# Attention ring schedule: a timed planner that places score, maxima and turn items after each exponent tile

A Trainium2 kernel in raw Bass, reviewed for correctness before it was run.

## The reference

~~~python
import numpy as np
import jax
import jax.numpy as jnp
def _softmax(x, axis=-1):
    return jax.nn.softmax(x, axis=axis)
def _gelu(x):
    return jax.nn.gelu(x, approximate=True)
def _silu(x):
    return jax.nn.silu(x)
def _sigmoid(x):
    return jax.nn.sigmoid(x)
def _layernorm(x, axis=-1, eps=1e-05):
    m = jnp.mean(x, axis=axis, keepdims=True)
    v = jnp.var(x, axis=axis, keepdims=True)
    return (x - m) / jnp.sqrt(v + eps)
def _scatter_add(tgt, idx, src, axis=0):
    return tgt.at[idx].add(src)
def _segment_sum(src, seg, n):
    return jax.ops.segment_sum(src, seg, n)
kernel_name = 'mk_hybrid_d1_jaxref_r4_00306e'
def setup_inputs(seed: int=0):
    np.random.seed(seed)
    _w = jnp.asarray
    def _L0_attn_a_setup():
        import jax, jax.numpy as jnp
        import numpy as np
        import math
        DIM = 256
        HEADS = 16
        HEAD_DIM = DIM // HEADS
        key = jax.random.key(seed)
        ks = jax.random.split(key, 7)
        b, n = (2, 512)
        scale = 1.0 / math.sqrt(DIM)
        x = jax.random.normal(ks[0], (b, n, DIM), dtype=jnp.float32)
        Wq = jax.random.normal(ks[1], (DIM, DIM), dtype=jnp.float32) * scale
        Wk = jax.random.normal(ks[2], (DIM, DIM), dtype=jnp.float32) * scale
        Wv = jax.random.normal(ks[3], (DIM, DIM), dtype=jnp.float32) * scale
        Wo = jax.random.normal(ks[4], (DIM, DIM), dtype=jnp.float32) * scale
        bo = jnp.zeros((DIM,), dtype=jnp.float32)
        denom_bias = jnp.zeros((1, HEADS, 1, 1), dtype=jnp.float32)
        return {'x': x, 'Wq': Wq, 'Wk': Wk, 'Wv': Wv, 'Wo': Wo, 'bo': bo, 'denom_bias': denom_bias}
    _L0_attn_a_in = _L0_attn_a_setup()
    def _L0_attn_b_setup():
        import jax, jax.numpy as jnp
        import numpy as np
        key = jax.random.key(seed)
        ks = jax.random.split(key, 5)
        B, S, D = (2, 512, 256)
        scale = 0.02
        return {'x': jax.random.normal(ks[0], (B, S, D), dtype=jnp.float32), 'q_proj_weight': jax.random.normal(ks[1], (D, D), dtype=jnp.float32) * scale, 'k_proj_weight': jax.random.normal(ks[2], (D, D), dtype=jnp.float32) * scale, 'v_proj_weight': jax.random.normal(ks[3], (D, D), dtype=jnp.float32) * scale, 'o_proj_weight': jax.random.normal(ks[4], (D, D), dtype=jnp.float32) * scale}
    _L0_attn_b_in = _L0_attn_b_setup()
    def _L0_ffn_setup():
        import jax, jax.numpy as jnp
        import numpy as np
        T, Z, D_DIM = (8, 512, 256)
        N_EXP, P_SLOT, H = (64, 32, 256)
        LN_EPS = 1e-05
        key = jax.random.key(seed)
        k = jax.random.split(key, 5)
        s = 0.02
        return {'x': jax.random.normal(k[0], (T, Z, D_DIM), dtype=jnp.float32), 'phi_w': jax.random.normal(k[1], (N_EXP * P_SLOT, D_DIM), dtype=jnp.float32) * s, 'phi_b': jax.random.normal(k[2], (N_EXP * P_SLOT,), dtype=jnp.float32) * s, 'expert_w': jax.random.normal(k[3], (N_EXP, D_DIM, H), dtype=jnp.float32) * s, 'expert_b': jax.random.normal(k[4], (N_EXP, H), dtype=jnp.float32) * s}
    _L0_ffn_in = _L0_ffn_setup()
    _d = {'L0_attn_a_x': _L0_attn_a_in['x'], 'L0_attn_a_Wq': _L0_attn_a_in['Wq'], 'L0_attn_a_Wk': _L0_attn_a_in['Wk'], 'L0_attn_a_Wv': _L0_attn_a_in['Wv'], 'L0_attn_a_Wo': _L0_attn_a_in['Wo'], 'L0_attn_a_bo': _L0_attn_a_in['bo'], 'L0_attn_a_denom_bias': _L0_attn_a_in['denom_bias'], 'L0_attn_b_q_proj_weight': _L0_attn_b_in['q_proj_weight'], 'L0_attn_b_k_proj_weight': _L0_attn_b_in['k_proj_weight'], 'L0_attn_b_v_proj_weight': _L0_attn_b_in['v_proj_weight'], 'L0_attn_b_o_proj_weight': _L0_attn_b_in['o_proj_weight'], 'L0_ffn_phi_w': _L0_ffn_in['phi_w'], 'L0_ffn_phi_b': _L0_ffn_in['phi_b'], 'L0_ffn_expert_w': _L0_ffn_in['expert_w'], 'L0_ffn_expert_b': _L0_ffn_in['expert_b']}
    _x0 = _d['L0_attn_a_x']
    _d['L0_attn_a_x'] = jax.random.normal(jax.random.fold_in(jax.random.key(seed), 1), (1, 4096, 256), dtype=_x0.dtype)
    del _x0
    return _d
def reference(L0_attn_a_x, L0_attn_a_Wq, L0_attn_a_Wk, L0_attn_a_Wv, L0_attn_a_Wo, L0_attn_a_bo, L0_attn_a_denom_bias, L0_attn_b_q_proj_weight, L0_attn_b_k_proj_weight, L0_attn_b_v_proj_weight, L0_attn_b_o_proj_weight, L0_ffn_phi_w, L0_ffn_phi_b, L0_ffn_expert_w, L0_ffn_expert_b):
    def _L0_attn_a_ref(x, Wq, Wk, Wv, Wo, bo, denom_bias):
        import jax, jax.numpy as jnp
        import numpy as np
        import math
        DIM = 256
        HEADS = 16
        HEAD_DIM = DIM // HEADS
        b, n, d = x.shape
        h, hd = (HEADS, HEAD_DIM)
        def split_heads(t):
            return t.reshape(b, n, h, hd).transpose(0, 2, 1, 3)
        q = split_heads(x @ Wq.T)
        k = split_heads(x @ Wk.T)
        v = split_heads(x @ Wv.T)
        sim = jnp.einsum('bhid,bhjd->bhij', q, k) / math.sqrt(hd)
        causal_mask = jnp.triu(jnp.ones((n, n), dtype=bool), k=1)
        neg = -jnp.finfo(sim.dtype).max
        sim = jnp.where(causal_mask, neg, sim)
        sim_max = jnp.max(sim, axis=-1, keepdims=True)
        exp_sim = jnp.exp(sim - sim_max)
        denom = jnp.sum(exp_sim, axis=-1, keepdims=True) + jnp.exp(denom_bias)
        attn = exp_sim / denom
        out = jnp.einsum('bhij,bhjd->bhid', attn, v)
        out = out.transpose(0, 2, 1, 3).reshape(b, n, d)
        return out @ Wo.T + bo
    def _L0_attn_b_ref(x, q_proj_weight, k_proj_weight, v_proj_weight, o_proj_weight):
        import jax, jax.numpy as jnp
        import numpy as np
        num_heads = 16
        B, S, d_in = x.shape
        d_k = q_proj_weight.shape[0]
        head_size = d_k // num_heads
        def split_heads(t):
            return t.reshape(B, S, num_heads, head_size).transpose(0, 2, 1, 3)
        q = split_heads(jnp.einsum('bsd,kd->bsk', x, q_proj_weight))
        k = split_heads(jnp.einsum('bsd,kd->bsk', x, k_proj_weight))
        v = split_heads(jnp.einsum('bsd,kd->bsk', x, v_proj_weight))
        scale = jnp.float32(head_size) ** (-0.5)
        scores = jnp.einsum('bhtc,bhkc->bhtk', q, k) * scale
        causal = jnp.tril(jnp.ones((S, S), dtype=bool))
        scores = jnp.where(causal, scores, -jnp.inf)
        attn = jax.nn.softmax(scores, axis=-1)
        out = jnp.einsum('bhtk,bhkc->bhtc', attn, v)
        out = out.transpose(0, 2, 1, 3).reshape(B, S, d_k)
        return jnp.einsum('bsv,dv->bsd', out, o_proj_weight)
    def _L0_ffn_ref(x, phi_w, phi_b, expert_w, expert_b):
        import jax, jax.numpy as jnp
        import numpy as np
        T, Z, D_DIM = (8, 512, 256)
        N_EXP, P_SLOT, H = (64, 32, 256)
        LN_EPS = 1e-05
        t, z, d = x.shape
        n = expert_w.shape[0]
        p = phi_w.shape[0] // n
        logits = (jnp.einsum('tzd,ed->tze', x, phi_w) + phi_b).reshape(t, z, n, p)
        D = jax.nn.softmax(logits, axis=3)
        C = jax.nn.softmax(logits, axis=2)
        X_tilde = jnp.einsum('tznp,tzd->npd', D, x)
        X_tilde = jnp.clip(X_tilde, -33000.0, 65000.0)
        mu = jnp.mean(X_tilde, axis=-1, keepdims=True)
        var = jnp.mean(jnp.square(X_tilde - mu), axis=-1, keepdims=True)
        X_tilde = (X_tilde - mu) * jax.lax.rsqrt(var + LN_EPS)
        X_tilde = jnp.tanh(X_tilde)
        Y_tilde = jnp.einsum('npd,ndH->npH', X_tilde, expert_w) + expert_b[:, None, :]
        Y = jnp.einsum('tznp,npH->tzH', C, Y_tilde)
        return Y
    x = L0_attn_a_x
    x = x + _L0_attn_a_ref(_layernorm(x, axis=-1), L0_attn_a_Wq, L0_attn_a_Wk, L0_attn_a_Wv, L0_attn_a_Wo, L0_attn_a_bo, L0_attn_a_denom_bias)
    x = x + _L0_ffn_ref(_layernorm(x, axis=-1), L0_ffn_phi_w, L0_ffn_phi_b, L0_ffn_expert_w, L0_ffn_expert_b)
    x = x + _L0_attn_b_ref(_layernorm(x, axis=-1), L0_attn_b_q_proj_weight, L0_attn_b_k_proj_weight, L0_attn_b_v_proj_weight, L0_attn_b_o_proj_weight)
    x = x + _L0_ffn_ref(_layernorm(x, axis=-1), L0_ffn_phi_w, L0_ffn_phi_b, L0_ffn_expert_w, L0_ffn_expert_b)
    return x
_drawn_inputs = setup_inputs
def setup_inputs(seed=0):
    import zlib
    import numpy as np
    out = dict(_drawn_inputs(seed))
    spreads = {'L0_attn_a_bo': (0.0, 0.1), 'L0_attn_a_denom_bias': (0.0, 2.0)}
    factors = {'L0_attn_b_q_proj_weight': 8.0, 'L0_attn_b_k_proj_weight': 8.0, 'L0_ffn_phi_b': 8.0}
    for name, (base, spread) in spreads.items():
        noise = np.random.default_rng([zlib.crc32(name.encode()), seed]).standard_normal(out[name].shape)
        drawn = base * np.exp(spread * noise) if base else spread * noise
        out[name] = jnp.asarray(drawn.astype(out[name].dtype))
    for name, factor in factors.items():
        out[name] = (out[name] * factor).astype(out[name].dtype)
    return out
~~~

## The kernel before

This version deadlocked:

~~~text
DeadlockException: Deadlock detected!
simulate(): machine quiescent with 31 timeline(s) still parked — deadlock:
  core 0 I-1134: parked on SemWait { wait: SyncWait { sync_type: semaphore, id: 107, ant_name: Some("a_att_ring_read"), wait_mode: sem_ge_imm, wait_value: Some(666), wait_reg: None }, receive_overhead_ns: 0 }
  core 0 I-14355: parked on SemWait { wait: SyncWait { sync_type: semaphore, id: 122, ant_name: Some("a_att_pv_done"), wait_mode: sem_ge_imm, wait_value: Some(111), wait_reg: None }, receive_overhead_ns: 4 }
  core 0 I-1510: parked on SemWait { wait: SyncWait { sync_type: semaphore, id: 108, ant_name: Some("a_att_m_full"), wait_mode: sem_ge_imm, wait_value: Some(17), wait_reg: None }, receive_overhead_ns: 8 }
  core 0 I-20016: parked on SemWait { wait: SyncWait { sync_type: semaphore, id: 106, ant_name: Some("a_att_ring_ready"), wait_mode: sem_ge_imm, wait_value: Some(662), wait_reg: None }, receive_overhead_ns: 7 }
  core 0 I-20018: parked on DeviceAcquire { device: Engine { engine: DVE, component: WAIT_STAGE }, role: OTHER, parts: DeviceParts { mask: 65535, mode: 0 } }
  core 0 I-20020: parked on DeviceAcquire { device: Engine { engine: DVE, component: WAIT_STAGE }, role: OTHER, parts: DeviceParts { mask: 65535, mode: 0 } }
  core 0 I-20022: parked on DeviceAcquire { device: Engine { engine: DVE, component: WAIT_STAGE }, role: OTHER, parts: DeviceParts { mask: 65535, mode: 0 } }
[cut]
~~~

Parts that the change does not touch are left out, as marked.

~~~python
from contextlib import ExitStack, contextmanager
import concourse.bass as bass
from concourse import mybir
F32 = mybir.dt.float32
BF16 = mybir.dt.bfloat16
F16 = mybir.dt.float16
U32 = mybir.dt.uint32
ALU = mybir.AluOpType
ACT = mybir.ActivationFunctionType
AX = mybir.AxisListType
P = 128
N, D = 4096, 256
T = N // P
DC = D // P
HEADS, HD = 16, 16
SCALE = float(HD) ** -0.5
EPS = 1e-5
NEG = -3.0e38
BANK = 512
ROWS = 3 * HD
ROWS_M = ROWS + 3
QK_TOP = 2.0 ** 12
QK_BOUND = 2.0 * D
M_SCALE = 2.0 ** -15
VW = HD + 1
G = N // BANK
KB = BANK // P
SLOTS, NE, PS = 2048, 64, 32
EB = SLOTS // P
XLN_SCALE = 256.0
D_SCALE = 2.0 ** 14
TOP = 2.0 ** 14
TERMS = tuple((i, j, c) for i, j in ((0, 0), (0, 1), (1, 0)) for c in range(DC))
# ... lines 34 to 36 left out
def phase_of(nc, tag):
    sems = []
    def sem(name):
        sems.append(nc.alloc_semaphore(f"{tag}_{name}"))
        return sems[-1]
    with ExitStack() as ctx:
        yield ctx, sem, lambda name, shape, dt=F32: ctx.enter_context(nc.sbuf_tensor(f"{tag}_{name}", shape, dt))
# ... lines 44 to 49 left out
class Scales:
# ... lines 51 to 54 left out
    def make(self, dve, flat, gathered_at, chain, gathered):
        dve.tensor_reduce(self.top[:, :], flat, AX.X, ALU.max).then_inc(chain, 1)
        dve.tensor_reduce(self.bottom[:, :], flat, AX.X, ALU.min).then_inc(chain, 1)
        dve.wait_ge(chain, 2)
        dve.scalar_tensor_tensor(self.largest[:, :], self.bottom[:, :], -1.0, self.top[:, :], ALU.mult, ALU.max).then_inc(chain, 1)
        dve.wait_ge(chain, 3)
        dve.tensor_copy(self.spread[:, :], self.largest[:, :].broadcast_to([P, P])).then_inc(chain, 1)
        dve.wait_ge(gathered, 1)
        dve.tensor_reduce(self.top[:, :], gathered_at, AX.X, ALU.max).then_inc(chain, 1)
        dve.wait_ge(chain, 5)
        dve.tensor_scalar(self.largest[:, :], self.top[:, :], 2.0 ** -60, 2.0 ** 120, ALU.max, ALU.min).then_inc(chain, 1)
        dve.wait_ge(chain, 6)
        dve.tensor_scalar(self.power[:, :].bitcast(U32), self.largest[:, :].bitcast(U32), 0x7F800000, None,
# ... lines 68 to 71 left out
        return 8
    def gather(self, pe, m, at, chain, gathered):
        pe.wait_ge(chain, 4)
        pe.matmul(at, self.spread[:, :], m.ident[:, :], start=True, stop=True).then_inc(gathered, 1)
    def cut(self, dve, flat, parts, done):
        dve.tensor_scalar(parts[:, 0, :], flat, self.scale[:, 0:1], None, ALU.mult).then_inc(done, 1)
        dve.wait_ge(done, 1)
        dve.scalar_tensor_tensor(parts[:, 1, :], flat, self.scale[:, 0:1], parts[:, 0, :],
                                 ALU.mult, ALU.subtract).then_inc(done, 1)
def load_and_cut(nc, m, ps, x_in, phi_in, pb_in, phi_parts, pb_parts, qk_weights):
    with phase_of(nc, "cut") as (ctx, sem, sb):
# ... lines 83 to 139 left out
        def _(dve):
# ... lines 141 to 150 left out
            dve.wait_ge(w_loaded, 64)
            dve.tensor_reduce(wtop[:, :], wqk[:, :, :], AX.X, ALU.max, apply_absolute_value=True).then_inc(w_chain, 1)
            dve.wait_ge(w_chain, 1)
            dve.tensor_copy(wspread[:, :, :], wtop[:, :].unsqueeze(2).broadcast_to([P, 4, P])).then_inc(w_chain, 1)
# ... lines 155 to 165 left out
            dve.wait_ge(w_gathered, 1)
            dve.tensor_reduce(wtop[:, :], ps[:, BANK:2 * BANK].rearrange("p (i n) -> p i n", i=4), AX.X, ALU.max).then_inc(w_chain, 1)
            dve.wait_ge(w_chain, 3)
            dve.tensor_scalar(wtop[:, :], wtop[:, :], 2.0 ** -60, 2.0 ** 60, ALU.max, ALU.min).then_inc(w_chain, 1)
            dve.wait_ge(w_chain, 4)
            dve.tensor_scalar(wpower[:, :].bitcast(U32), wtop[:, :].bitcast(U32), 0x7F800000, None,
# ... lines 172 to 180 left out
def transposed(nc, ps, tag, src, dst, after=None):
    jobs = [(tg, c) for tg in range(T // 4) for c in range(DC)]
    def pe_part(pe, ident, ready, filled, act_copied, dve_copied, cut=False):
        for i, (tg, c) in enumerate(jobs):
            ready(pe, 4 * tg + 4)
# ... lines 186 to 194 left out
    def copy_part(eng, copy, odd, filled, copied):
        for i, (tg, c) in enumerate(jobs):
            if i % 2 == odd:
                eng.wait_ge(filled, i + 1)
                copy(dst[:, c, tg * BANK:(tg + 1) * BANK], ps[:, (i % 4) * BANK:(i % 4 + 1) * BANK]).then_inc(copied, 1)
    return pe_part, copy_part
def layernorm(nc, m, ps, tag, xln, xlnT, by_token=None, loads=()):
    cut = by_token is not None
    GT = 4
    with phase_of(nc, tag) as (ctx, sem, sb):
# ... lines 205 to 214 left out
        def group(t, g):
            return t[:, GT * g:GT * (g + 1)]
        def part_of(part, i):
            tg, c = jobs[i]
            return xlnT[:, part, c, tg * BANK:(tg + 1) * BANK], ps[:, (i % 4) * BANK:(i % 4 + 1) * BANK]
        @block.sync
        def _(sp):
            for dst, src in loads:
                sp.dma_start(dst, src).then_inc(loaded, 16)
            if loads:
                sp.wait_ge(loaded, 16 * len(loads))
        @block.vector
        def _(dve):
# ... lines 228 to 239 left out
            def normalise(g):
                dve.wait_ge(sd_done, g + 1)
                dve.reciprocal(group(rs, g), group(sd, g)).then_inc(rs_done, 1)
                dve.wait_ge(rs_done, (1 + cut) * g + 1)
                if cut:
                    dve.tensor_scalar(group(rs, g), group(rs, g), XLN_SCALE, None, ALU.mult).then_inc(rs_done, 1)
                    dve.wait_ge(rs_done, 2 * g + 2)
# ... lines 247 to 249 left out
            def take(g):
                for i in range(DC * g, DC * (g + 1)):
                    if cut:
                        low_part(i)
                    elif i % 2 == 1:
# ... lines 255 to 257 left out
            GROUPS = T // GT
# ... lines 259 to 267 left out
        def _(act):
# ... lines 269 to 272 left out
            for g in range(T // GT):
                if g + 1 < T // GT:
                    root(g + 1)
                if cut:
                    act.wait_ge(normed, GT * (g + 1))
                    act.copy(by_token[:, GT * g:GT * (g + 1), 0, :], xln[:, GT * g:GT * (g + 1), :]).then_inc(token_high, 1)
                for i in range(DC * g, DC * (g + 1)):
                    dst, bank = (part_of(0, i) if cut else
                                 (xlnT[:, i % DC, g * BANK:(g + 1) * BANK], ps[:, (i % 4) * BANK:(i % 4 + 1) * BANK]))
                    if cut or i % 2 == 0:
                        act.wait_ge(filled, i + 1)
                        act.copy(dst, bank).then_inc(act_copied, 1)
        @block.gpsimd
        def _(pool):
            if cut:
                for g in range(T // GT):
                    pool.wait_ge(token_high, g + 1)
# ... lines 290 to 292 left out
        def _(pe):
            pe_part(pe, m.ident[:, :], lambda eng, n: eng.wait_ge(normed, n), filled, act_copied, dve_copied, cut)
def project_qkv(nc, m, ps, tag, xlnT, v, layer, wq, wk, wv, parts_q, parts_k):
    HALF = N // 2
    NB = HALF // BANK
    with phase_of(nc, tag) as (ctx, sem, sb):
        w = [sb(f"w{i}", [P, DC, D]) for i in range(3)]
        cut = sb("cut", [P, 2, 2, HALF], F16)
        w_loaded = [sem(f"w_loaded{i}") for i in range(3)]
        made = sem("made")
# ... lines 303 to 309 left out
        def _(sp):
            for i, wi in enumerate((wq, wk, wv)):
                sp.dma_start(w[i][:, :, :], wi.rearrange("(c p) o -> p c o", p=P)).then_inc(w_loaded[i], 16)
            for j, (i, oc, hf) in enumerate(jobs):
                sp.wait_ge(low, NB * (j + 1))
                dst = (parts_q, parts_k)[i]
                for part in range(2):
                    sp.dma_start(dst[part, oc * P:(oc + 1) * P, hf * HALF:(hf + 1) * HALF],
                                 cut[:, j % 2, part, :]).then_inc(stored[j % 2], 16)
            for s in stored:
                sp.wait_ge(s, 32 * len(jobs) // 2)
        @block.tensor
        def _(pe):
            n = 0
            for j, (i, oc, hf) in enumerate(jobs):
                if oc == 0 and hf == 0:
                    pe.wait_ge(w_loaded[i], 16)
                for b in range(NB):
# ... lines 328 to 342 left out
        def _(act):
            n = 0
            for j, (i, oc, hf) in enumerate(jobs):
                scale = m.qk_scale[:, 2 * layer + i:2 * layer + i + 1]
                wait(act, stored[j % 2], 32 * (j // 2))
                for b in range(NB):
                    act.wait_ge(made, n + 1)
                    act.activation(cut[:, j % 2, 0, b * BANK:(b + 1) * BANK], ps[:, (n % 4) * BANK:(n % 4 + 1) * BANK],
                                   ACT.Copy, scale=scale).then_inc(high, 1)
                    n += 1
            for t in range(T):
                act.wait_ge(v_made, t + 1)
                act.activation(v[:, t, :, 0:HD], ps[:, (4 + t % 4) * BANK:(4 + t % 4) * BANK + D].rearrange("p (h d) -> p h d", d=HD),
                               ACT.Copy).then_inc(v_kept, 1)
        @block.gpsimd
        def _(pool):
            pool.memset(v[:, :, :, HD:VW], 1.0)
        @block.vector
        def _(dve):
            n = 0
            for j, (i, oc, hf) in enumerate(jobs):
                scale = m.qk_scale[:, 2 * layer + i:2 * layer + i + 1]
                for b in range(NB):
                    dve.wait_ge(high, n + 1)
                    dve.scalar_tensor_tensor(cut[:, j % 2, 1, b * BANK:(b + 1) * BANK], ps[:, (n % 4) * BANK:(n % 4 + 1) * BANK],
                                             scale, cut[:, j % 2, 0, b * BANK:(b + 1) * BANK],
                                             ALU.mult, ALU.subtract).then_inc(low, 1)
                    n += 1
QUADS = HEADS // 4
UNITS = [(quad, g) for quad in range(QUADS) for g in (range(G) if quad % 2 == 0 else range(G - 1, -1, -1))]
STEPS = [(u, kb) for u, (quad, g) in enumerate(UNITS) for kb in range(KB * (g + 1))]
NU, NS = len(UNITS), len(STEPS)
FIRST_STEP = [STEPS.index((u, 0)) for u in range(NU)] + [NS]
WIDE = 2 * BANK
TURNED_HEADS = (1, 0, 3, 2)
PLAIN_HEADS = (0, 2, 1, 3)
PT_RING = 2
ST_RING = 3
DIAG_BEFORE = [sum(kb >= KB * UNITS[u][1] for u, kb in STEPS[:s]) for s in range(NS + 1)]
def step_width(s):
    u, kb = STEPS[s]
    return BANK - P * max(0, kb - KB * UNITS[u][1])
def is_diagonal(s):
    u, kb = STEPS[s]
    return kb >= KB * UNITS[u][1]
def score_stream():
    MAXIMA_BEHIND, MARGIN = 4, 5.0
    items, cost, due = [], [], []
    held = None
    for u, (quad, g) in enumerate(UNITS):
        chunks = [("S", u, h, t, c, min(WIDE, P * (KB * g + t + 1) - WIDE * c))
                  for t in range(KB) for c in range((KB * g + t) // (WIDE // P) + 1) for h in TURNED_HEADS]
        for i, what in enumerate(chunks):
            items.append(what)
            cost.append(0.065 + what[5] / 960)
            if held is not None and i == MAXIMA_BEHIND - 1:
                items.append(("M", held))
                cost.append(0.5)
                due.append(sum(cost) + MARGIN)
        held = u
    items.append(("M", held))
    cost.append(0.5)
    total = sum(cost)
    spent = [0.0]
    for s in range(NS):
        spent.append(spent[-1] + 4 * (0.05 + step_width(s) / 1200))
    starts = [spent[FIRST_STEP[u]] for u in range(NU)]
    lead = 0.0
    for _ in range(20):
        pace = (total - lead) / starts[NU - 1]
        lead = max(0.0, *(due[u] - pace * starts[u] for u in range(NU - 1)))
    upto, n, done = [], 0, 0.0
    for s in range(NS):
        while n < len(items) and (done + cost[n] <= lead + pace * spent[s] or s >= FIRST_STEP[NU - 1]):
            done += cost[n]
            n += 1
        upto.append(n)
    return items, upto
def ring_schedule():
    items, upto = score_stream()
    first, slots, n = items[:upto[0]], [], upto[0]
    turn_at = {FIRST_STEP[u + 1] + 2: u for u in range(NU)}
    for s in range(NS):
        now = items[n:upto[min(s + 1, NS - 1)]]
        n += len(now)
        if s in turn_at:
            now = now + [("T", turn_at[s])]
        slots.append([now[len(now) * i // 4:len(now) * (i + 1) // 4] for i in range(4)])
    last = [("T", u) for s, u in turn_at.items() if s >= NS]
    return first, slots, last
FIRST_ITEMS, SLOT_ITEMS, LAST_ITEMS = ring_schedule()
RING_ITEMS = FIRST_ITEMS + [what for step in SLOT_ITEMS for slot in step for what in slot] + LAST_ITEMS
ITEM_AT = {what: n for n, what in enumerate(RING_ITEMS)}
ITEM_STEP = {what: -1 for what in FIRST_ITEMS} | {what: s for s, step in enumerate(SLOT_ITEMS) for slot in step for what in slot}
LAST_SCORE = [max(n for n, what in enumerate(RING_ITEMS) if what[0] == "S" and what[1] == u) for u in range(NU)]
MAXIMA_AFTER = [ITEM_STEP[RING_ITEMS[LAST_SCORE[u]]] for u in range(NU)]
PLACED = 8
def attention(nc, m, ps, tag, layer, v, attn, parts_q, parts_k, denom_bias):
    with phase_of(nc, tag) as (ctx, sem, sb):
        q = [[sb(f"q{i}{j}", [P, N], F16) for j in range(2)] for i in range(2)]
        k = [[sb(f"k{i}{j}", [P, N], F16) for j in range(2)] for i in range(2)]
        pt = sb("pt", [P, PT_RING, 4, BANK])
        osb = sb("osb", [P, 2, BANK])
        dump = sb("dump", [P, 2, WIDE], BF16)
        mx = [sb(f"mx{i}", [P, 4, KB, G // 2]) for i in range(2)]
        mfull = [sb(f"mfull{i}", [P, 4, KB]) for i in range(2)]
        mscaled, mrest = sb("mscaled", [P, 4, KB]), sb("mrest", [P, 4, KB])
        m3 = [sb(f"m3_{i}", [P, 4, 3, KB], F16) for i in range(2)]
        mt = [sb(f"mt_{i}", [4 * 3 * KB, P], F16) for i in range(4)]
        minus = sb("minus", [3, N], F16)
        den, rden = sb("den", [P, KB, 4]), sb("rden", [P, KB, 4])
        dbias = sb("dbias", [P, HEADS])
        ST, RING = 0, ST_RING * BANK
        OUT = ps[:, 7 * BANK:8 * BANK]
        set_up = sem("set_up")
        db_loaded, db_ready = sem("db_loaded"), sem("db_ready")
        p_loaded = [sem("p_loaded0"), sem("p_loaded1")]
        minus_placed = sem("minus_placed")
        ring_ready, ring_read = sem("ring_ready"), sem("ring_read")
        m_full = sem("m_full")
        m_chain = sem("m_chain")
        m_cut = sem("m_cut")
        m_placed = [sem(f"m_placed{i}") for i in range(PLACED)]
        st_ready, pt_ready = sem("st_ready"), sem("pt_ready")
        masked = sem("masked")
        pv_done = sem("pv_done")
        o_copied = sem("o_copied")
        d_chain = sem("d_chain")
        block = ctx.enter_context(nc.Block())
        LOADS = 16 * 4 * 4
        def slot_of(n):
            return RING + (n % 2) * WIDE
        @block.sync
        def _(sp):
            def load(quad):
                loaded = p_loaded[quad % 2]
                for h in range(4):
                    r, rows = 64 * (h % 2), slice((4 * quad + h) * HD, (4 * quad + h + 1) * HD)
                    qt, kt = q[quad % 2][h // 2], k[quad % 2][h // 2]
                    sp.dma_start(qt[r:r + HD, :], parts_q[0, rows, :]).then_inc(loaded, 16)
                    sp.dma_start(kt[r:r + 2 * HD, :], parts_k[:, rows, :]).then_inc(loaded, 16)
                    sp.dma_start(qt[r + HD:r + 3 * HD, :], parts_q[:, rows, :]).then_inc(loaded, 16)
                    sp.dma_start(kt[r + 2 * HD:r + 3 * HD, :], parts_k[0, rows, :]).then_inc(loaded, 16)
            def place(u):
                quad, g = UNITS[u]
                sp.wait_ge(ring_read, ITEM_AT["M", u] + 1)
                for h in range(4):
                    r = 64 * (h % 2) + ROWS
                    sp.dma_start(q[quad % 2][h // 2][r:r + 3, g * BANK:(g + 1) * BANK],
                                 mt[u % 4][3 * KB * h:3 * KB * (h + 1), :]
                                 ).then_inc(m_placed[u % PLACED], 16)
            if denom_bias is not None:
                sp.dma_start(dbias[:, :], denom_bias.rearrange("a h b c -> (a b c) h").partition_broadcast(P)
                             ).then_inc(db_loaded, 16)
# ... lines 497 to 503 left out
            placed = 0
            for quad in range(2, QUADS):
                over = FIRST_STEP[G * (quad - 1)]
                while placed < NU and ITEM_STEP["M", placed] < over:
                    place(placed)
                    placed += 1
                sp.wait_ge(st_ready, 4 * over)
                load(quad)
            for u in range(placed, NU):
                place(u)
            for i, s in enumerate(m_placed):
                sp.wait_ge(s, 64 * (NU // PLACED))
        @block.gpsimd
        def _(pool):
            pool.memset(minus[:, :], -1.0 / M_SCALE).then_inc(set_up, 1)
            def cut_maxima(u):
# ... lines 520 to 532 left out
                pool.wait_ge(m_cut, u + 1)
            cut = 0
            for s in range(-1, NS):
                if s >= 0 and is_diagonal(s):
                    pool.wait_ge(pt_ready, 4 * s + 4)
                    block_p = pt[:, s % PT_RING, :, 0:P]
                    pool.affine_select(out=block_p, in_=block_p, pattern=[[0, 4], [1, P]], compare_op=ALU.is_ge,
                                       fill=0.0, base=0, channel_multiplier=-1).then_inc(masked, 1)
                while cut < NU and MAXIMA_AFTER[cut] <= s:
                    cut_maxima(cut)
                    cut += 1
        @block.tensor
        def _(pe):
            count = [0]
            def item(what):
                n = count[0]
                count[0] += 1
                at = slot_of(n)
                wait(pe, ring_read, n - 1)
                if what[0] == "T":
                    u = what[1]
                    pe.wait_ge(o_copied, u + 1)
                    for t in range(KB):
                        mm = pe.transpose(ps[:, at + t * P:at + (t + 1) * P], osb[:, u % 2, t * P:(t + 1) * P], m.ident[:, :])
                    mm.then_inc(ring_ready, 1)
                    return
                if what[0] == "M":
                    u = what[1]
                    pe.wait_ge(m_cut, u + 1)
                    pe.transpose(ps[0:4 * 3 * KB, at:at + P // 2].bitcast(F16), m3[u % 2][:, :, :, :].rearrange("p h a t -> p (h a t)"),
                                 m.identh[:, :]).then_inc(ring_ready, 1)
                    return
                _, u, h, t, c, width = what
                quad, g = UNITS[u]
                if t == 0 and c == 0 and h == TURNED_HEADS[0] and u % G == 0:
                    pe.wait_ge(p_loaded[quad % 2], LOADS * (quad // 2 + 1))
                r, t0 = 64 * (h % 2), (KB * g + t) * P
                qt, kt = q[quad % 2][h // 2], k[quad % 2][h // 2]
                for b in range(0, width, BANK):
                    w = min(BANK, width - b)
                    mm = pe.matmul(ps[:, at + b:at + b + w], qt[r:r + ROWS, t0:t0 + P],
                                   kt[r:r + ROWS, c * WIDE + b:c * WIDE + b + w], start=True, stop=True)
                mm.then_inc(ring_ready, 1)
            def scores_t(s, i):
                u, kb = STEPS[s]
                quad, g = UNITS[u]
                n, h, width = 4 * s + i, PLAIN_HEADS[i], step_width(s)
                r, at = 64 * (h % 2), ST + (n % ST_RING) * BANK
                if kb == 0 and i == 0:
                    pe.wait_ge(m_placed[u % PLACED], 64 * (u // PLACED + 1))
                wait(pe, pt_ready, n - ST_RING + 1)
                pe.matmul(ps[:, at:at + width], k[quad % 2][h // 2][r:r + ROWS_M, kb * P:(kb + 1) * P],
                          q[quad % 2][h // 2][r:r + ROWS_M, (g + 1) * BANK - width:(g + 1) * BANK],
                          start=True, stop=True).then_inc(st_ready, 1)
            def p_v(s):
                u, kb = STEPS[s]
                quad, g = UNITS[u]
                width = step_width(s)
                if is_diagonal(s):
                    pe.wait_ge(masked, DIAG_BEFORE[s + 1])
                else:
                    pe.wait_ge(pt_ready, 4 * s + 4)
                if kb == 0:
                    wait(pe, o_copied, u)
                for h in range(4):
                    mm = pe.matmul(OUT[32 * h:32 * h + VW, BANK - width:BANK], v[:, kb, 4 * quad + h, :],
                                   pt[:, s % PT_RING, h, 0:width], start=(kb == 0), stop=(kb == KB * (g + 1) - 1))
                mm.then_inc(pv_done, 1)
            for what in FIRST_ITEMS:
                item(what)
            pe.wait_ge(minus_placed, 16 * 8)
            pe.wait_ge(db_ready, 1)
            for s in range(NS):
                for i in range(4):
                    scores_t(s, i)
                    for what in SLOT_ITEMS[s][i]:
                        item(what)
                if s:
                    p_v(s - 1)
            p_v(NS - 1)
            for what in LAST_ITEMS:
                item(what)
        @block.scalar
        def _(act):
            unscale = act.alloc_register(f"{tag}_unscale")
            act.reg_load(unscale, m.qk_unscale[0:1, layer:layer + 1].bitcast(U32))
            def copy_out(u):
                act.wait_ge(pv_done, FIRST_STEP[u + 1])
                if u >= 2:
                    act.wait_ge(ring_ready, ITEM_AT["T", u - 2] + 1)
                act.activation(osb[:, u % 2, :], OUT, ACT.Copy).then_inc(o_copied, 1)
            if denom_bias is not None:
                act.wait_ge(db_loaded, 16)
                act.activation(dbias[:, :], dbias[:, :], ACT.Exp).then_inc(db_ready, 1)
            for s in range(NS):
                if s - 1 in FIRST_STEP[1:]:
                    copy_out(FIRST_STEP.index(s - 1) - 1)
                wait(act, pv_done, s - PT_RING + 1)
                for i in range(4):
                    n, width = 4 * s + i, step_width(s)
                    at = ST + (n % ST_RING) * BANK
                    act.wait_ge(st_ready, n + 1)
                    act.activation(pt[:, s % PT_RING, PLAIN_HEADS[i], 0:width], ps[:, at:at + width], ACT.Exp,
                                   scale=unscale).then_inc(pt_ready, 1)
            copy_out(NU - 1)
        @block.vector
        def _(dve):
            dve.memset(OUT, 0.0).then_inc(db_ready, 1)
            if denom_bias is not None:
                dve.wait_ge(db_ready, 2)
            def divide(u, at):
                quad, g = UNITS[u]
                turned = ps[:, at:at + BANK].rearrange("p (t h c) -> p t h c", t=KB, h=4)
                ops = 1 if denom_bias is None else 2
                source = turned[:, :, :, HD]
                if denom_bias is not None:
                    dve.tensor_tensor(den[:, :, :], source, dbias[:, 4 * quad:4 * quad + 4].unsqueeze(1).broadcast_to([P, KB, 4]),
                                      ALU.add).then_inc(d_chain, 1)
                    dve.wait_ge(d_chain, ops * u + 1)
                    source = den[:, :, :]
                dve.reciprocal(rden[:, :, :], source).then_inc(d_chain, 1)
                dve.wait_ge(d_chain, ops * (u + 1))
                dve.tensor_tensor(attn[:, KB * g:KB * (g + 1), 4 * HD * quad:4 * HD * (quad + 1)].rearrange("p t (h d) -> p t h d", h=4),
                                  turned[:, :, :, 0:HD], rden[:, :, :].unsqueeze(3).broadcast_to([P, KB, 4, HD]),
                                  ALU.mult).then_inc(ring_read, 1)
            for n, what in enumerate(RING_ITEMS):
                at = slot_of(n)
                dve.wait_ge(ring_ready, n + 1)
                if what[0] == "T":
                    divide(what[1], at)
                    continue
                if what[0] == "M":
                    u = what[1]
                    if u >= 4:
                        dve.wait_ge(m_placed[(u - 4) % PLACED], 64 * ((u - 4) // PLACED + 1))
                    dve.tensor_copy(mt[u % 4][:, :], ps[0:4 * 3 * KB, at:at + P // 2].bitcast(F16)).then_inc(ring_read, 1)
                    continue
                _, u, h, t, c, width = what
                g = UNITS[u][1]
                place = mx[u % 2][:, h, t, c:c + 1]
                if c * WIDE + width == P * (KB * g + t + 1):
                    dve.tensor_tensor_reduce(dump[:, n % 2, 0:width], ps[:, at:at + width], m.mask_qk[:, WIDE - width:WIDE], 1.0, NEG,
                                             ALU.add, ALU.max, place).then_inc(ring_read, 1)
                else:
                    dve.tensor_reduce(place, ps[:, at:at + width], AX.X, ALU.max).then_inc(ring_read, 1)
                if n == LAST_SCORE[u]:
                    dve.wait_ge(ring_read, n + 1)
                    wait(dve, m_cut, u - 1)
                    dve.tensor_reduce(mfull[u % 2][:, :, :], mx[u % 2][:, :, :, 0:g // 2 + 1], AX.X, ALU.max).then_inc(m_full, 1)
def project_out(nc, m, ps, tag, attn, wo, bias):
    with phase_of(nc, tag) as (ctx, sem, sb):
# ... lines 684 to 692 left out
        def _(sp):
            sp.dma_start(w[:, :, :], wo.rearrange("(c p) o -> p c o", p=P)).then_inc(w_loaded, 16)
            if bias is not None:
                sp.dma_start(brow[:, :], bias.partition_broadcast(P)).then_inc(b_loaded, 16)
        @block.tensor
# ... lines 698 to 712 left out
        def _(pool):
            if bias is not None:
                pool.wait_ge(b_loaded, 16)
                for t in range(T):
                    pool.tensor_tensor(m.x[:, t, :], m.x[:, t, :], brow[:, :], ALU.add).then_inc(biased, 1)
        @block.vector
        def _(dve):
            copy_part(dve, dve.tensor_copy, 1, filled, dve_copied)
            for t in range(T):
                if bias is not None:
                    dve.wait_ge(biased, t + 1)
                dve.wait_ge(made, t + 1)
                dve.tensor_tensor(m.x[:, t, :], ps[:, (4 + t % 4) * BANK:(4 + t % 4) * BANK + D], m.x[:, t, :],
                                  ALU.add).then_inc(added, 1)
def dispatch(nc, m, ps, tag, xtok, xlnT, phi, pb3, xacc, mct):
    SUPERS = T // 2
    UNIT = SLOTS // 2
    UN = UNIT // PS
    with phase_of(nc, tag) as (ctx, sem, sb):
# ... lines 732 to 741 left out
        LOGITS, XACC, TURN = 0, 4, 6
# ... lines 743 to 768 left out
        def logits_in(s):
            return not (isinstance(s, int) and s == SUPERS)
        def products_in(s, u):
            return not (isinstance(s, int) and s - 1 - (u == 0) < 0)
        def turns(s, u):
            return u in (0, 2) and not (isinstance(s, int) and (2 * s + u // 2 == 0 or 2 * s + u // 2 > 2 * SUPERS))
        @block.scalar
        def _(act):
            def run(s, parity, u):
                n = 4 * s + u
                if logits_in(s):
                    act.wait_ge(sub_done, n + 1)
                    wait(act, d_ready, n - 3)
                    act.activation(ex[:, u, :], shifted[:, u % 2, :], ACT.Exp, scale=m.unscale[:, 0:1]).then_inc(e_done, 1)
                if u < 4 and (logits_in(s) or u == 0) and not (isinstance(n, int) and n == 0):
                    v, p = (u - 1) % 4, parity if u else 1 - parity
                    base = 5 * (2 * s + u // 2)
# ... lines 786 to 800 left out
        def _(pe):
            def run(s, parity, u):
                n = 4 * s + u
                if logits_in(s):
                    wait(pe, sub_done, n - 1)
                    for b in range(UNIT // BANK):
                        out = ps[:, (LOGITS + 2 * (u % 2) + b) * BANK:(LOGITS + 2 * (u % 2) + b + 1) * BANK]
                        e0 = (u % 2) * UNIT + b * BANK
                        for i, (xp, pp, c) in enumerate(TERMS):
                            pe.matmul(out, xlnT[:, xp:xp + 1, c, bass.ds((2 * s + u // 2) * P, P)].rearrange("p a n -> p (a n)"),
                                      phi[:, pp, c, e0:e0 + BANK], start=(i == 0), stop=False)
# ... lines 812 to 829 left out
                if turns(s, u):
                    tile = 2 * s + u // 2 - 1
                    pe.wait_ge(c_chain, 5 * tile + 5)
                    wait(pe, c_kept, tile)
                    pe.transpose(ps[0:3 * PS, TURN * BANK:TURN * BANK + P // 2].bitcast(BF16),
                                 m3[:, :, :].rearrange("p a s -> p (a s)"), m.identb[:, :]).then_inc(c_turned, 1)
# ... lines 836 to 850 left out
        def _(dve):
            dve.memset(xacc[:, :, :], 0.0).then_inc(cleared, 1)
            dve.wait_ge(cleared, 1)
            def sums(n, u):
# ... lines 855 to 859 left out
                dve.reciprocal(rd[:, u % 2, :], sd[:, u % 2, :]).then_inc(sum_done, 1)
            def keep_turned(tile):
                dve.wait_ge(c_turned, tile + 1)
                dve.tensor_copy(mct[0:3 * PS, bass.ds(tile * P, P)],
                                ps[0:3 * PS, TURN * BANK:TURN * BANK + P // 2].bitcast(BF16)).then_inc(c_kept, 1)
            def run(s, parity, u):
                n = 4 * s + u
                if logits_in(s):
                    at = (LOGITS + 2 * (u % 2)) * BANK
                    l3 = ps[:, at:at + UNIT].rearrange("p (n q) -> p n q", q=PS)
                    dve.wait_ge(l_ready, n + 1)
                    dve.tensor_reduce(md[:, u % 2, :], l3, AX.X, ALU.max).then_inc(md_done, 1)
                    dve.tensor_reduce(mcp[:, u % 2, :], ps[:, at:at + UNIT].rearrange("p (n q) -> p q n", q=PS),
                                      AX.X, ALU.max).then_inc(md_done, 1)
                    dve.wait_ge(md_done, 2 * n + 1)
                    wait(dve, e_done, n - 1)
# ... lines 876 to 878 left out
                    if u % 2 == 1:
                        dve.wait_ge(md_done, 2 * n + 2)
                        dve.tensor_tensor(mc[:, :], mcp[:, 0, :], mcp[:, 1, :], ALU.max).then_inc(c_chain, 1)
                if (logits_in(s) or u == 0) and not (isinstance(n, int) and n == 0):
                    sums(n - 1, (u - 1) % 4)
# ... lines 884 to 903 left out
def experts(nc, m, ps, tag, xacc, yt, ew, eb_in):
    RING = 4
    with phase_of(nc, tag) as (ctx, sem, sb):
# ... lines 907 to 929 left out
        def _(dve):
            dve.tensor_scalar(xacc[:, :, :], xacc[:, :, :], -33000.0, 65000.0, ALU.max, ALU.min).then_inc(clipped, 1)
            dve.wait_ge(clipped, 1)
            for b in range(EB):
# ... lines 934 to 981 left out
def combine(nc, m, ps, tag, xlnT, phi, pbcol, mct, yt, out):
    AHEAD = 10
    TURNS = [("exp", b) for b in range(AHEAD - 4)]
# ... lines 985 to 988 left out
    NT = 3
    with phase_of(nc, tag) as (ctx, sem, sb):
# ... lines 991 to 996 left out
        LT, Y = 0, 4
        SUM = GATHER = 7
# ... lines 999 to 1022 left out
        def _(pe):
            def run(g, parity, logits, products):
# ... lines 1025 to 1034 left out
                def product(i):
# ... lines 1036 to 1043 left out
                    if i == EB - 1:
                        mm.then_inc(y_ready, 1)
                def total():
                    pe.wait_ge(y_cut, 2)
                    pe.wait_ge(x_added, g)
# ... lines 1049 to 1096 left out
        def _(dve):
# ... lines 1098 to 1104 left out
            def run(g, parity, logits, products):
# ... lines 1106 to 1126 left out
                for half in range(2):
                    xt = m.x[:, bass.ds(4 * (g - 1) + 2 * half, 2), :]
                    banks = ps[:, (Y + 2 * half) * BANK:(Y + 2 * half + 2) * BANK].rearrange("p (a n) -> p a n", a=2)
                    last = dve.scalar_tensor_tensor(xt, banks[:, :, 0:D],
                                                    scales.back[:, 0:1], xt, ALU.mult, ALU.add)
                last.then_inc(x_added, 1)
            groups(dve, run)
        @block.sync
# ... lines 1135 to 1144 left out
def build(nc, t, out):
    with ExitStack() as ctx:
        sb = lambda n, shape, dt=F32: ctx.enter_context(nc.sbuf_tensor(n, shape, dt))
        ps_t = ctx.enter_context(nc.psum_tensor("ps", [P, 8 * BANK], F32))
# ... lines 1149 to 1158 left out
        phi_parts = nc.dram_tensor("phi_parts", (2, P, DC, SLOTS), F16).ap()
        pb_parts = nc.dram_tensor("pb_parts", (1, 3, SLOTS), BF16).ap()
        load_and_cut(nc, m, ps, t["x"], t["phi_wT"], t["phi_b"], phi_parts, pb_parts,
                     (t["a_WqT"], t["a_WkT"], t["b_WqT"], t["b_WkT"]))
        def attention_layer(tag, layer, wq, wk, wv, wo, bias, denom_bias):
            parts_q = nc.dram_tensor(f"{tag}_parts_q", (2, D, N), F16).ap()
            parts_k = nc.dram_tensor(f"{tag}_parts_k", (2, D, N), F16).ap()
            with nc.sbuf_tensor(f"{tag}_attn", [P, T, D], F32) as attn:
                with nc.sbuf_tensor(f"{tag}_v", [P, T, HEADS, VW], F32) as v:
                    with nc.sbuf_tensor(f"{tag}_xlnT", [P, DC, N], F32) as xlnT:
# ... lines 1169 to 1172 left out
        def mixture_layer(tag, last):
            with ExitStack() as c2:
                sb2 = lambda n, shape, dt=F32: c2.enter_context(nc.sbuf_tensor(f"{tag}_{n}", shape, dt))
# ... lines 1176 to 1180 left out
                with nc.sbuf_tensor(f"{tag}_xtok", [P, T, 2, D], F16) as xtok:
                    with nc.sbuf_tensor(f"{tag}_xln", [P, T, D], F32) as xln:
# ... lines 1183 to 1190 left out
def kernel(**inputs):
# ... lines 1192 to 1208 left out
    for name, a in arrays.items():
        a = _np.ascontiguousarray(a)
        given[f"in_{name}"] = a
        t[name] = nc.dram_tensor(f"in_{name}", a.shape, _mybir.dt.from_np(a.dtype), kind="ExternalInput").ap()
    out = nc.dram_tensor("out", (1, N, D), _mybir.dt.float32, kind="ExternalOutput").ap()
# ... lines 1214 to 1217 left out
~~~

## The change

The order in which TensorE feeds the two-slot PSUM ring is now produced by a small build-time timeline of TensorE, VectorE and ScalarE, instead of a cost-paced score stream. Row-max scores run at most three units ahead of the unit being exponentiated. Scores of quads 2 and 3 are held until the quad that owns the same q/k buffers is finished and reloaded. Each maxima transpose goes out once its cut should be ready, each output turn goes out a fixed number of tiles after its unit ends, and items attach to single tiles rather than to quarters of a step.

~~~diff
--- before.py
+++ after.py
@@ -384,57 +384,63 @@
     return BANK - P * max(0, kb - KB * UNITS[u][1])
 def is_diagonal(s):
     u, kb = STEPS[s]
     return kb >= KB * UNITS[u][1]
-def score_stream():
-    MAXIMA_BEHIND, MARGIN = 4, 5.0
-    items, cost, due = [], [], []
-    held = None
-    for u, (quad, g) in enumerate(UNITS):
-        chunks = [("S", u, h, t, c, min(WIDE, P * (KB * g + t + 1) - WIDE * c))
-                  for t in range(KB) for c in range((KB * g + t) // (WIDE // P) + 1) for h in TURNED_HEADS]
-        for i, what in enumerate(chunks):
-            items.append(what)
-            cost.append(0.065 + what[5] / 960)
-            if held is not None and i == MAXIMA_BEHIND - 1:
-                items.append(("M", held))
-                cost.append(0.5)
-                due.append(sum(cost) + MARGIN)
-        held = u
-    items.append(("M", held))
-    cost.append(0.5)
-    total = sum(cost)
-    spent = [0.0]
-    for s in range(NS):
-        spent.append(spent[-1] + 4 * (0.05 + step_width(s) / 1200))
-    starts = [spent[FIRST_STEP[u]] for u in range(NU)]
-    lead = 0.0
-    for _ in range(20):
-        pace = (total - lead) / starts[NU - 1]
-        lead = max(0.0, *(due[u] - pace * starts[u] for u in range(NU - 1)))
-    upto, n, done = [], 0, 0.0
-    for s in range(NS):
-        while n < len(items) and (done + cost[n] <= lead + pace * spent[s] or s >= FIRST_STEP[NU - 1]):
-            done += cost[n]
-            n += 1
-        upto.append(n)
-    return items, upto
+def score_items(u):
+    g = UNITS[u][1]
+    return [("S", u, h, t, c, min(WIDE, P * (KB * g + t + 1) - WIDE * c))
+            for t in range(KB) for c in range((KB * g + t) // (WIDE // P) + 1) for h in TURNED_HEADS]
 def ring_schedule():
-    items, upto = score_stream()
-    first, slots, n = items[:upto[0]], [], upto[0]
-    turn_at = {FIRST_STEP[u + 1] + 2: u for u in range(NU)}
-    for s in range(NS):
-        now = items[n:upto[min(s + 1, NS - 1)]]
-        n += len(now)
-        if s in turn_at:
-            now = now + [("T", turn_at[s])]
-        slots.append([now[len(now) * i // 4:len(now) * (i + 1) // 4] for i in range(4)])
-    last = [("T", u) for s, u in turn_at.items() if s >= NS]
-    return first, slots, last
-FIRST_ITEMS, SLOT_ITEMS, LAST_ITEMS = ring_schedule()
-RING_ITEMS = FIRST_ITEMS + [what for step in SLOT_ITEMS for slot in step for what in slot] + LAST_ITEMS
+    SCORE_US, EXP_US, PE_US, PV_US = (0.065, 1 / 960), (0.05, 1 / 1200), 0.11, 1.0
+    CUT_US, PLACE_US, LOAD_US = 2.2, 3.5, 16.0
+    QUEUE_US, UNITS_AHEAD = 0.7, 3
+    scores = [what for u in range(NU) for what in score_items(u)]
+    after = [[] for _ in range(4 * NS + 1)]
+    n = tile = 0
+    now = reduced = exped = 0.0
+    cut_at, placed_at, over_at, turn = {}, {}, {}, 0
+    while n < len(scores) or tile < 4 * NS or turn < NU:
+        u_now = STEPS[min(tile // 4, NS - 1)][0]
+        cut = [u for u, at in cut_at.items() if at <= now]
+        if cut:
+            del cut_at[cut[0]]
+            after[tile].append(("M", cut[0]))
+            reduced = max(reduced, now) + 0.3
+            placed_at[cut[0]] = reduced + PLACE_US
+            continue
+        if turn < NU and tile >= min(4 * (FIRST_STEP[turn + 1] + 2) + 3, 4 * NS):
+            after[tile].append(("T", turn))
+            reduced = max(reduced, now) + 0.9
+            turn += 1
+            continue
+        if n < len(scores) and reduced - now < QUEUE_US:
+            what = scores[n]
+            u = what[1]
+            quad = UNITS[u][0]
+            if u <= u_now + UNITS_AHEAD and (quad < 2 or now >= over_at.get(quad - 2, now + 1) + LOAD_US):
+                after[tile].append(what)
+                now += PE_US * (1 + (what[5] > BANK))
+                reduced = max(reduced, now) + SCORE_US[0] + SCORE_US[1] * what[5]
+                n += 1
+                if n == len(scores) or scores[n][1] != u:
+                    cut_at[u] = reduced + CUT_US
+                continue
+        if tile < 4 * NS and exped - now < QUEUE_US and placed_at.get(u_now, now + 1) <= now:
+            s, i = divmod(tile, 4)
+            now += PE_US
+            exped = max(exped, now) + EXP_US[0] + EXP_US[1] * step_width(s)
+            if i == 3:
+                now += PV_US
+                if s + 1 in FIRST_STEP and UNITS[STEPS[s][0]][1] == UNITS[G * (STEPS[s][0] // G + 1) - 1][1]:
+                    over_at[UNITS[STEPS[s][0]][0]] = now
+            tile += 1
+            continue
+        now += 0.05
+    return after
+ITEMS_AFTER = ring_schedule()
+RING_ITEMS = [what for items in ITEMS_AFTER for what in items]
 ITEM_AT = {what: n for n, what in enumerate(RING_ITEMS)}
-ITEM_STEP = {what: -1 for what in FIRST_ITEMS} | {what: s for s, step in enumerate(SLOT_ITEMS) for slot in step for what in slot}
+ITEM_STEP = {what: (tile - 1) // 4 for tile, items in enumerate(ITEMS_AFTER) for what in items}
 LAST_SCORE = [max(n for n, what in enumerate(RING_ITEMS) if what[0] == "S" and what[1] == u) for u in range(NU)]
 MAXIMA_AFTER = [ITEM_STEP[RING_ITEMS[LAST_SCORE[u]]] for u in range(NU)]
 PLACED = 8
 def attention(nc, m, ps, tag, layer, v, attn, parts_q, parts_k, denom_bias):
@@ -597,21 +603,23 @@
                 for h in range(4):
                     mm = pe.matmul(OUT[32 * h:32 * h + VW, BANK - width:BANK], v[:, kb, 4 * quad + h, :],
                                    pt[:, s % PT_RING, h, 0:width], start=(kb == 0), stop=(kb == KB * (g + 1) - 1))
                 mm.then_inc(pv_done, 1)
-            for what in FIRST_ITEMS:
+            for what in ITEMS_AFTER[0]:
                 item(what)
             pe.wait_ge(minus_placed, 16 * 8)
             pe.wait_ge(db_ready, 1)
             for s in range(NS):
                 for i in range(4):
                     scores_t(s, i)
-                    for what in SLOT_ITEMS[s][i]:
+                    if s == NS - 1 and i == 3:
+                        break
+                    for what in ITEMS_AFTER[4 * s + i + 1]:
                         item(what)
                 if s:
                     p_v(s - 1)
             p_v(NS - 1)
-            for what in LAST_ITEMS:
+            for what in ITEMS_AFTER[4 * NS]:
                 item(what)
         @block.scalar
         def _(act):
             unscale = act.alloc_register(f"{tag}_unscale")
~~~

## The check

The check is the build for the chip, then a run in the instruction-level simulator with its race detector on. The run must end, and the outputs must be finite and agree with the reference within bounds. The ways it can end:

A. it passes
B. a data race: two accesses to the same memory (SBUF, PSUM or DRAM) that nothing orders, a PSUM bank conflict among them
C. a semaphore race: a wait that different increments can meet, or an increment or clear that is not ordered with a wait and can change what the wait sees
D. deadlock or hang: instructions wait on each other for ever, whether the build finds the cycle, the simulator stops, or the run times out
E. NaN or inf turns up in an output or on the way
F. wrong values: finite, but they differ from the reference by more than the check allows
G. a read of memory that was never written or still holds another tile's data, or an access out of bounds
H. the build refuses the kernel: no space, an operand or instruction that the hardware rules do not allow, or a check of the builder such as low-precision accumulation
I. the chip stops the program with an error

## The review, before the run

**Why the old order stuck.** Quads 0 and 1 give 640 score items. With 15 maxima items and the turns so far, the first score of unit 16 is item 661, and ("M", 15) follows four scores later as item 665. The parked waits match: VectorE on ring_ready 662, sync on ring_read 666. Sync would not run `load(2)` before `place(15)`, while M 15 sat behind scores that needed `load(2)`.

**Is that cycle gone?** A score of unit 16 needs `u <= u_now + UNITS_AHEAD`, so `u_now >= 13`. Sync's list before `load(2)` holds M items with `ITEM_STEP < FIRST_STEP[8]`, so units up to about 11. All of them precede any quad 2 score. Quad 3 is alike: unit 24 needs `u_now >= 21`, while `load(3)` follows step `FIRST_STEP[16]`. M 8 and M 16 land no later than `after[4*over]`, which `(tile - 1) // 4` counts as step over-1, so they are placed before the st_ready wait.

**GpSimd order, the least trusted place.** Pool masks diagonal step s (`pt_ready, 4 * s + 4`) before cutting a unit whose last score is in step s. If M u sat before tile 4s+3 of that same step, TensorE and Pool would lock.
- The last score is 512 or 1024 wide, so it costs at least 0.6 us. CUT_US adds 2.2, so M comes at least 2.8 us after it.
- Tiles 4s to 4s+3 are gated only by the 0.7 us exponent queue, at 0.477 us or less each. With interleaved scores that is under about 2 us.
- M can therefore only fall in `after[4s+4]` or later, when all four tiles are issued. Exponents of step s need only `pv_done >= s-1`, issued at the end of step s-1.
- A stall at a unit's first tile collects items in `after[4F]`, which has the same safe shape.

**Turns.** T u goes out after tile 4(F+2)+2. It needs copy_out(u), which ScalarE runs before the exponents of step F+1 once `pv_done >= F`; `p_v(F-1)` is issued at the end of step F. The last turn falls in `ITEMS_AFTER[4 * NS]`, emitted after `p_v(NS - 1)`; the `break` keeps it from being issued twice.

**Counts and reuse.**
- Ring: TensorE waits ring_read n-1, VectorE waits ring_ready n+1, one increment per item of each kind. Safe in any order.
- mt[u % 4]: VectorE waits place(u-4). Unit u is scored only when `u_now >= u-3`, so that placement has already been waited on.
- m_placed[u % 8]: place(u+8) cannot start before unit u's wait has passed.
- mx and m3 pairs: a unit has at least 16 scores, about 6.4 us of VectorE time, so M u precedes the first score of u+2. The hidden body of `cut_maxima` is assumed to guard m3.
- q/k reload: `sp.wait_ge(st_ready, 4 * over)` covers the plain scores, and the turned scores are earlier on TensorE. place() writes rows 48 to 50, which the turned score matmuls do not read.
- osb: copy_out(u) waits for T(u-2), at least seven steps earlier.
- OUT: `wait(pe, o_copied, u)` orders it against copy_out.

**Planner mechanics.** It terminates: over_at is set at units 7 and 15, tiles need placed_at, and `after` has 4*NS+1 entries. Every S, M and T is emitted once, in unit order within its kind. No visible code uses the removed names.

**Older doubts.** `pe.wait_ge(db_ready, 1)` can be met by ScalarE's Exp or VectorE's memset. The memset is also ordered by the ring_read waits inside `ITEMS_AFTER[0]`. T 30 and T 31 are adjacent in the ring and share rden, but that is a same-engine write after read, also present before. Shapes, dtypes, space and arithmetic do not change.

Chances: A 83, B 4, C 2, D 6, E 1, F 2, G 1, H 1, I 0.

Forecast: A.

## The result

The version failed with a data race.

~~~text
RaceCondition: Single-core race (core 0)
WRITE(b_att_rden) without proper synchronization with prior op READ(b_att_rden) which is DVE instruction #5334, but this WRITE is only synchronized with DVE instructions through #5333.
Prior Instruction I-48555 : DVE TensorTensor wait:S[b_att_d_chain]>=29 out=[dt.float32@b_attn_set+3264:[[8192, 128], [256, 4], [1, 64]]] in=[dt.float32@ps_set+1536:[[4096, 128], [32, 16], [1, 16]], dt.float32@b_att_rden_set:[[16, 128], [1, 16], [0, 16]]] op=AluOpType.mult  update:S[b_att_ring_read]++1
Current Instruction I-48557 : DVE Reciprocal wait:S[b_att_ring_ready]>=1342 out=[dt.float32@b_att_rden_set:[[16, 128], [1, 16]]] in=[dt.float32@ps_set+2576:[[4096, 128], [32, 16]]]  update:S[b_att_d_chain]++1
~~~

## The repair

A later version passed the same check. Against the failing version:

~~~diff
--- before.py
+++ after.py
@@ -647,18 +647,20 @@
         def _(dve):
             dve.memset(OUT, 0.0).then_inc(db_ready, 1)
             if denom_bias is not None:
                 dve.wait_ge(db_ready, 2)
             def divide(u, at):
                 quad, g = UNITS[u]
                 turned = ps[:, at:at + BANK].rearrange("p (t h c) -> p t h c", t=KB, h=4)
                 ops = 1 if denom_bias is None else 2
                 source = turned[:, :, :, HD]
+                if u:
+                    dve.wait_ge(ring_read, ITEM_AT["T", u - 1] + 1)
                 if denom_bias is not None:
                     dve.tensor_tensor(den[:, :, :], source, dbias[:, 4 * quad:4 * quad + 4].unsqueeze(1).broadcast_to([P, KB, 4]),
                                       ALU.add).then_inc(d_chain, 1)
                     dve.wait_ge(d_chain, ops * u + 1)
                     source = den[:, :, :]
                 dve.reciprocal(rden[:, :, :], source).then_inc(d_chain, 1)
                 dve.wait_ge(d_chain, ops * (u + 1))
                 dve.tensor_tensor(attn[:, KB * g:KB * (g + 1), 4 * HD * quad:4 * HD * (quad + 1)].rearrange("p t (h d) -> p t h d", h=4),
                                   turned[:, :, :, 0:HD], rden[:, :, :].unsqueeze(3).broadcast_to([P, KB, 4, HD]),
~~~

## Why

The race is on `rden`, a single buffer that every call of `divide` in an attention layer shares. The last `tensor_tensor` of `divide(u, at)` reads it. The `dve.reciprocal(rden[:, :, :], source)` of the next call overwrites it. In a layer without a bias, no semaphore orders that write after that read when two turn items are neighbours in the ring.

The message identifies the trips. The multiply waits `S[b_att_d_chain]>=29`. The wait is `ops * (u + 1)`; an odd value means `ops` is 1, so there is no denominator bias in this layer and u is 28. The output offset agrees: unit 28 is quad 3, g 3, and 4·3·256 + 64·3 = 3264. The reciprocal waits for ring_ready 1342, so it is ring item 1341. There are 1280 scores, 32 maxima and 32 turns, 1344 items in all. Turns leave in unit order and turn 31 is last, so items 1341, 1342 and 1343 are turns 29, 30 and 31. Turn 28 is item 1340; its PSUM offset 1536 is the even ring slot.

The ring's slot waits order items two or more apart, not neighbours. TensorE issues item n after `wait(pe, ring_read, n - 1)`, which covers VectorE's work through item n-2. For item 1341 that is ring_read 1340, which stops before turn 28. One score or maxima item between two turns would have closed the gap.

The other VectorE wait does not help. The multiply of unit 28 waited on the reciprocal of unit 28, which is why the tool says the write is synchronised through #5333. The multiply is #5334, and nothing waits for its `ring_read` increment before the next reciprocal.

In the layer with a bias, the `den` add sits between. `dve.wait_ge(d_chain, ops * u + 1)` waits for that add, which follows the multiply in VectorE's order. That explains why the report names b_att.

The new planner made the turns neighbours. `UNITS_AHEAD` of 3 admits unit 31's scores from unit 28 on, and the item numbers show that all scores and maxima precede turn 28. The hazard is older, though. In the old schedule all score and maxima items were out before step `FIRST_STEP[NU - 1]`, so turn 30 at step NS-2 and turn 31 in `LAST_ITEMS` were already adjacent. That version deadlocked in a_att and never reached them.

The repair adds `if u:` and `dve.wait_ge(ring_read, ITEM_AT["T", u - 1] + 1)`. For u = 29 the wait is ring_read 1341, which only the multiply of unit 28 can complete. This is a real cure: the write cannot issue until the read has finished, for every pair of turns and any schedule that sends the turns in unit order. In such a schedule it cannot deadlock, because the awaited increment comes from an earlier VectorE instruction. In the layer with a bias the wait is redundant. The diff contains nothing else.

The later version keeps the same planner and passes, so the check found no fault in the schedule itself. Giving `rden` two buffers would also separate neighbours; not run. Only the first race was printed, so reports for turns 29/30 and 30/31 follow from the count, not from a run.

## On a chip

Harm on a chip is not shown. The Trainium skill's "VectorE: DVE Perf Modes" page says the drain between Vector instructions is not a data-visibility fence and measures stale data for a same-engine read after write, but it measures nothing for a write after a read. VectorE's queue is strict FIFO, so the earlier multiply may well read `rden` in time; neither the page nor the code guarantees it.

## The review in hindsight

The review named the cause and then dismissed it: "T 30 and T 31 are adjacent in the ring and share rden, but that is a same-engine write after read, also present before." It gave B a chance of 4.

Two things were assumed there. The first was that program order on one engine satisfies the race detector. The code waits on VectorE's own results again and again, with `dve.wait_ge(d_chain, ops * (u + 1))` and `dve.wait_ge(ring_read, n + 1)`, which was reason to ask what wait covers the overwrite.

The second was that presence in the earlier version showed safety. The statement about the earlier code is correct, but that version stopped in a_att and never ran those two turns.

The line "Ring: ... Safe in any order" holds for the PSUM slots, which are two deep, but not for `rden`, which is one deep. Setting `wait(pe, ring_read, n - 1)` beside `rden` shows that neighbours are unordered. Following the path without a bias shows that no add stands between them. The review also listed only the last pair, while four turns end the ring.

## What to carry to other kernels

When a schedule is reordered, list the scratch buffers that each kind of item shares and compare their depth with the distance that the semaphores order. A two-slot ring orders items two apart; a single scratch buffer needs some other wait when items of one kind become neighbours. Check each optional path separately, since an extra instruction with its wait can hide the gap in one layer and leave it open in another. A hazard carried over from a version that never ran that far has not been tested.
